# A change to a kernel

A Trainium2 kernel in raw Bass for eight cores. Each change is traced through the code before it is run; then its result is given, and at the end why.

## The inputs

From the reference program:

~~~python
kernel_name = 'mk_seq_postln_d1_jaxref_1024_0634b2'
def setup_inputs(seed: int = 0):
    np.random.seed(seed)
    _w = jnp.asarray
    def _L0_attn_setup():
        import jax, jax.numpy as jnp
        import numpy as np
        B, S, E, H, D = (2, 2048, 1024, 16, 64)
        key = jax.random.key(seed)
        ks = jax.random.split(key, 9)
        sc = 0.02
        return {'x': jax.random.normal(ks[0], (B, S, E), dtype=jnp.float32), 'Wq': jax.random.normal(ks[1], (H, E, D), dtype=jnp.float32) * sc, 'bq': jax.random.normal(ks[2], (H, D), dtype=jnp.float32) * sc, 'Wk': jax.random.normal(ks[3], (H, E, D), dtype=jnp.float32) * sc, 'bk': jax.random.normal(ks[4], (H, D), dtype=jnp.float32) * sc, 'Wv': jax.random.normal(ks[5], (H, E, D), dtype=jnp.float32) * sc, 'bv': jax.random.normal(ks[6], (H, D), dtype=jnp.float32) * sc, 'Wo': jax.random.normal(ks[7], (E, E), dtype=jnp.float32) * sc, 'bo': jax.random.normal(ks[8], (E,), dtype=jnp.float32) * sc}
    _L0_attn_in = _L0_attn_setup()
    def _L0_ffn_setup():
        import jax, jax.numpy as jnp
        import numpy as np
        DIM = 1024
        HIDDEN = 3072
        SCALE = 1.0 / 127.0
        def _dequant(w_int, dtype):
            return w_int.astype(dtype) * jnp.asarray(SCALE, dtype)
        key = jax.random.key(seed)
        k_x, k_g, k_u, k_d = jax.random.split(key, 4)
        x = jax.random.normal(k_x, (4, 2048, DIM), dtype=jnp.float32)
        w_gate = jax.random.randint(k_g, (HIDDEN, DIM), -127, 128, dtype=jnp.int32)
        w_up = jax.random.randint(k_u, (HIDDEN, DIM), -127, 128, dtype=jnp.int32)
        w_down = jax.random.randint(k_d, (DIM, HIDDEN), -127, 128, dtype=jnp.int32)
        return {'x': x, 'w_gate': w_gate, 'w_up': w_up, 'w_down': w_down}
    _L0_ffn_in = _L0_ffn_setup()
    _d = {
        "L0_attn_x": _L0_attn_in["x"],
        "L0_attn_Wq": _L0_attn_in["Wq"],
        "L0_attn_bq": _L0_attn_in["bq"],
        "L0_attn_Wk": _L0_attn_in["Wk"],
        "L0_attn_bk": _L0_attn_in["bk"],
        "L0_attn_Wv": _L0_attn_in["Wv"],
        "L0_attn_bv": _L0_attn_in["bv"],
        "L0_attn_Wo": _L0_attn_in["Wo"],
        "L0_attn_bo": _L0_attn_in["bo"],
        "L0_ffn_w_gate": _L0_ffn_in["w_gate"],
        "L0_ffn_w_up": _L0_ffn_in["w_up"],
        "L0_ffn_w_down": _L0_ffn_in["w_down"],
    }
    _x0 = _d["L0_attn_x"]
    _d["L0_attn_x"] = jax.random.normal(jax.random.fold_in(jax.random.key(seed), 1), (4, 4096, 1024), dtype=_x0.dtype)
    del _x0
    return _d
~~~

## The kernel

This version passes the check below. Parts that the changes do not touch are left out, as marked.

~~~python
import numpy as np
import ml_dtypes
from contextlib import ExitStack
import concourse.bass as bass
import concourse.mybir as mybir
from concourse.bass_utils import run_bass_kernel_spmd
F32 = mybir.dt.float32
BF16 = mybir.dt.bfloat16
I32 = mybir.dt.int32
AF = mybir.ActivationFunctionType
ALU = mybir.AluOpType
SEQ, EMB, NHEAD, DHEAD, HID = 4096, 1024, 16, 64, 3072
NPAIR, NEC, NHC = 8, 8, 24
NQ = 2048
NTC = SEQ // 128
SCALE = 0.125
FS2 = 1.0 / (127.0 * 127.0)
EPS = 1e-5
NSLOT = 7
LAG = 3
GAP = 1.5
NY2 = 4
SBUF0 = 16512
KB = 1024
class Plan:
    def __init__(self):
        self.tiles = []
        self.blocks = []
        self.block_tiles = []
        self.units = []
        self.unit_no = {}
        self.row_units = []
        self.pe = []
        self.act = []
        self.dve = []
        self.masked = {}
# ... lines 37 to 52 left out
    def _first_units(self):
        for i in range(8):
            self._unit('K', 0, i)
            self._unit('V', 0, 2 * i)
            self._unit('V', 0, 2 * i + 1)
            if i % 2:
                self._unit('Q', 0, i // 2)
            if 1 <= i <= 4:
                self._unit('V', 1, i - 1)
    def _attention(self):
        slots = self._slots()
        n = len(self.tiles)
        steps = []
        for k, (first, last) in enumerate(slots):
            steps += [(first + (last - first) * e / 8, k, e) for e in range(8)]
        norms, parts = {}, []
        for g in range(n + LAG):
            b4 = g - LAG
            if b4 >= 0 and b4 < n - LAG:
                self.pe.append(('PV', (b4, b4 % 2)))
            if g < n:
                self.pe.append(('S', g))
                self.act.append(('X', g))
                for qt in norms.pop(g - 2, ()):
                    self.act.append(('R', qt))
                    norms.setdefault(-g - 1, []).append(qt)
                self._steps(steps, g + 0.5, norms, g)
                if g - 1 in self.masked:
                    self.dve.append(('M', g - 1))
                if parts:
                    self.dve.append(('B', parts.pop(0)))
                for qt in norms.pop(-g, ()):
                    self.dve.append(('N', qt))
                if b4 >= 0:
                    if b4 < n - LAG:
                        self.pe.append(('PV', (b4, 1 - b4 % 2)))
                    self._block_end(b4, parts)
                self._steps(steps, g + 1, norms, g)
        self.dve.append(('M', n - 1))
        self._steps(steps, 2 * n, norms, n - 1)
        for some in norms.values():
            self.act.extend(('R', qt) for qt in some if ('R', qt) not in self.act)
            self.dve.extend(('N', qt) for qt in some)
        for qt in range(4):
            self._unit('T', qt)
        for g in range(n - LAG, n):
            self.pe.append(('PV', (g, g % 2)))
            self._unit('T', 4 + g - (n - LAG))
            self.pe.append(('PV', (g, 1 - g % 2)))
            self._block_end(g, parts)
        self._unit('T', 7)
    def _block_end(self, g, parts):
        p, t, _, _, _ = self.tiles[g]
        b = 4 * p + t
        if g == self.block_tiles[b][-1]:
            self.dve.append(('D', b))
            parts.extend((b, i) for i in range(4))
            if b == len(self.blocks) - 1:
                self.dve.extend(('B', x) for x in parts)
    def _steps(self, steps, now, norms, g):
        while steps and steps[0][0] < now:
            _, k, e = steps.pop(0)
            self.pe.append(('R', (k, e)))
            if e == 7 and k:
                no = self.row_units[k - 1]
                self.dve.append(('E', no))
                if self.units[no][0] == 'W' and self.units[no][2] == 1:
                    norms.setdefault(g, []).append(self.units[no][1])
    def _slots(self):
        def kq(p):
            return [('K', p, 0), ('K', p, 1), ('Q', p, 0), ('K', p, 2), ('K', p, 3), ('Q', p, 1),
                    ('K', p, 4), ('K', p, 5), ('Q', p, 2), ('K', p, 6), ('K', p, 7), ('Q', p, 3)]
        def v(g, first, last):
            return [('V', g, i) for i in range(first, last)]
        beside = [(0, 68, kq(1) + v(1, 4, 10)), (68, 136, v(1, 10, 16) + kq(2)),
                  (136, 204, kq(3) + v(2, 0, 6)), (204, 272, v(2, 6, 12) + kq(4)),
                  (272, 340, v(2, 12, 16) + kq(5) + v(3, 0, 2)), (340, 408, v(3, 2, 8) + kq(6)),
                  (408, 440, v(3, 8, 16)), (440, 476, kq(7)[:9]), (476, 490, kq(7)[9:]),
                  (492, 540, [('W', qt, half) for qt in range(8) for half in range(2)])]
        slots = []
        for first, last, units in beside:
            each = (last - first) / len(units)
            for i, unit in enumerate(units):
                self.row_units.append(self._new(*unit))
                slots.append((first + each * i, first + each * (i + 1) - GAP))
        slots.append((last, last + 1))
        return slots
    def _network(self):
        def waves(*ws):
            for w in ws:
                self.pe.append(('G', w))
                self.act.append(('G', w))
                self.dve.append(('H', w))
        waves(0, 1, 2)
        for qt in range(8, 16):
            self._unit('W', qt, 0)
            self._unit('W', qt, 1)
            self.act.append(('R', qt))
            waves(2 * qt - 13)
            self.dve.append(('N', qt))
            waves(2 * qt - 12)
            self._unit('T', qt)
        waves(*range(19, 48))
        for half in range(2):
            if half:
                waves(*range(48, 96))
            for qt in range(8 * half, 8 * half + 8):
                self._unit('Y', qt, 0)
                if qt % 8:
                    self.dve.append(('N', 16 + qt - 1))
                self._unit('Y', qt, 1)
                self.act.append(('R', 16 + qt))
            self.dve.append(('N', 16 + qt))
    def _new(self, *unit):
        self.unit_no[unit] = len(self.units)
        self.units.append(unit)
        return self.unit_no[unit]
    def _unit(self, *unit):
        u = self._new(*unit)
        self.pe.append(('U', u))
        self.dve.append(('E', u))
    def done(self, *unit):
        return self.unit_no[unit] + 1
def build():
# ... lines 177 to 188 left out
    ]:
        d[name] = nc.dram_tensor(name, list(shape), dt, kind="ExternalInput").ap()
    y = nc.dram_tensor('y', [NQ, EMB], F32, kind="ExternalOutput").ap()
    es.enter_context(nc.sbuf_tensor('arena', [128, 207 * KB], mybir.dt.uint8))
    def place(name, kb, shape, dt):
        return nc.alloc_sbuf_tensor_at(name, list(shape), dt, offset=SBUF0 + int(kb * KB))
    o_allT = place('o_allT', 0, [128, NPAIR, NQ], BF16)
    x1T = place('x1T', 0, [128, NEC, NQ], BF16)
    xT = place('xT', 32, [128, NEC, SEQ], BF16)
    x1 = place('x1', 32, [128, 16, EMB], BF16)
# ... lines 199 to 201 left out
    V2 = place('V2', 96, [128, 2, NTC, 2, 3, 64], BF16)
    wo_sb = place('wo_sb', 96, [128, NPAIR, EMB], BF16)
# ... lines 204 to 209 left out
    wq_sb = place('wq_sb', 168, [128, 2, NEC, 128], BF16)
    wk_sb = place('wk_sb', 172, [128, 2, NEC, 128], BF16)
    wv_sb = place('wv_sb', 176, [128, 2, NEC, 256], BF16)
    xq_sb = place('xq_sb', 176, [128, 2, EMB], F32)
    PT = place('PT', 184, [128, NSLOT, 2, 512], BF16)
# ... lines 215 to 218 left out
    ident = place('ident_sb', 206, [128, 128], BF16)
# ... lines 220 to 227 left out
    ps_s = [es.enter_context(nc.psum_tensor(f'ps_s{i}', [128, 2, 512], F32)) for i in range(2)]
    ps_u = [es.enter_context(nc.psum_tensor(f'ps_u{i}', [128, 512], F32)) for i in range(2)]
    ps_o = es.enter_context(nc.psum_tensor('ps_o', [128, 2, 512], F32))
    def own(ec, qt, part):
        return xT[part, ec, qt * 1024:(qt + 1) * 1024].rearrange("p (c k) -> p c k", k=128)[:, :, 0:64]
    def hslot(hc):
        return (hc + 8) % NHC
    plan = Plan()
    ntile = len(plan.tiles)
    def sem(name):
        return es.enter_context(nc.semaphore(name))
# ... lines 239 to 242 left out
    sem_xin = [sem(f'sem_xin{i}') for i in range(8)]
    sem_wk = [sem(f'sem_wk{i}') for i in range(2)]
    sem_wq = [sem(f'sem_wq{i}') for i in range(2)]
    sem_wv = [sem(f'sem_wv{i}') for i in range(2)]
    sem_wo = sem('sem_wo')
# ... lines 248 to 250 left out
    sem_unit = sem('sem_unit')
    sem_ev = sem('sem_ev')
    sem_s = sem('sem_s')
    sem_exp = sem('sem_exp')
    sem_mask = sem('sem_mask')
    sem_half = sem('sem_half')
    sem_pv = sem('sem_pv')
    sem_low = sem('sem_low')
    sem_o = sem('sem_o')
    sem_sum = sem('sem_sum')
    sem_rb = sem('sem_rb')
    sem_on = sem('sem_on')
# ... lines 263 to 267 left out
    sem_n = sem('sem_n')
# ... lines 269 to 275 left out
    with nc.Block() as block:
        @block.sync
        def _(sp):
            for name, dst in consts:
                sp.dma_start(dst[:], d[name]).then_inc(sem_const, 16)
            sp.dma_start(bv_sb[:], d['bv'][:, 0:2]).then_inc(sem_const, 16)
            for g in range(2, 4):
                sp.wait_ge(sem_ev, plan.done('V', g - 2, 15))
                sp.dma_start(bv_sb[:, g % 2], d['bv'][:, g]).then_inc(sem_bv[g % 2], 16)
            sp.wait_ge(sem_s, plan.block_tiles[4 * 6 + 3][-1] + 1)
            sp.dma_start(bo_sb[:], d['bo']).then_inc(sem_bo, 16)
            for qt in range(16):
                if qt < 2:
                    sp.wait_ge(sem_unit, plan.done('V', 3, 15))
                else:
                    sp.wait_ge(sem_ev, plan.done('W', qt - 2, 1))
                sp.dma_start(xq_sb[:, qt % 2], d['xq'][qt * 128:(qt + 1) * 128]).then_inc(
                    sem_xq[qt % 2], 16)
            for j in range(16):
                sp.wait_ge(sem_n, 16 + j + 1)
                sp.dma_start(y[j * 128:(j + 1) * 128], y2[:, j % NY2]).then_inc(sem_y[j % NY2], 16)
            for i in range(NY2):
                sp.wait_ge(sem_y[i], 16 * (16 // NY2))
        @block.gpsimd
        def _(pool):
            def load_qk(p):
                if p >= 2:
                    pool.wait_ge(sem_unit, plan.done('K', p - 2, 7))
                    pool.wait_ge(sem_unit, plan.done('Q', p - 2, 3))
                pool.dma_start(wk_sb[:, p % 2], d['wk'][p]).then_inc(sem_wk[p % 2], 16)
                pool.dma_start(wq_sb[:, p % 2], d['wq'][p]).then_inc(sem_wq[p % 2], 16)
            def load_v(g):
                if g >= 2:
                    pool.wait_ge(sem_unit, plan.done('V', g - 2, 15))
                pool.dma_start(wv_sb[:, g % 2], d['wv'][g]).then_inc(sem_wv[g % 2], 16)
            def load_x(b):
                pool.dma_start(xT[:, :, b * 512:(b + 1) * 512], d['x'][b]).then_inc(sem_xin[b], 16)
            def add_bias(qt):
                pool.wait_ge(sem_xq[qt % 2], 16 * (qt // 2 + 1))
                pool.tensor_add(xq_sb[:, qt % 2], xq_sb[:, qt % 2], bo_sb[:]).then_inc(sem_xqb, 1)
            def load_gu(i):
                if i >= 4:
                    pool.wait_ge(sem_u, 2 * (i - 3))
                hc = i % NHC
                pool.dma_start(wgb[:, i % 4], d['wg'][hc]).then_inc(sem_wgu[i % 4], 16)
                pool.dma_start(wub[:, i % 4], d['wu'][hc]).then_inc(sem_wgu[i % 4], 16)
            pool.dma_start(wk_sb[:, 0], d['wk'][0]).then_inc(sem_wk[0], 16)
            load_x(0)
            load_v(0)
            pool.memset(V2[:, :, :, :, 1, :], 1.0).then_inc(sem_set, 1)
            pool.memset(eps_sb[:], EPS).then_inc(sem_set, 1)
            load_x(1)
            load_v(1)
            pool.dma_start(wq_sb[:, 0], d['wq'][0]).then_inc(sem_wq[0], 16)
            for b in range(2, 8):
                load_x(b)
# ... lines 332 to 336 left out
            for p in range(4, NPAIR):
                load_qk(p)
            pool.wait_ge(sem_pv, plan.block_tiles[4 * 5 + 3][-1] + 1)
            pool.dma_start(wo_sb[:], d['wo']).then_inc(sem_wo, 16)
            pool.wait_ge(sem_bo, 16)
            add_bias(0)
            add_bias(1)
            pool.wait_ge(sem_unit, plan.done('K', 7, 7))
            pool.wait_ge(sem_unit, plan.done('Q', 7, 3))
            for i in range(4):
                load_gu(i)
            for qt in range(2, 10):
                add_bias(qt)
            for qt in range(10, 16):
                load_gu(qt - 6)
                add_bias(qt)
            pool.wait_ge(sem_pv, ntile)
            pool.wait_ge(sem_n, 16)
            for c in range(6):
                pool.dma_start(wd_sb[:, 4 * c:4 * c + 4],
# ... lines 357 to 359 left out
                load_gu(i)
        @block.tensor
        def _(pe):
            def project(unit, ps, e, rows, **where):
                kind, a, i = unit
                first = rows.start == 0
                if kind == 'K':
                    inst = pe.matmul(ps[:], wk_sb[rows, a % 2, e, :], xT[rows, e, i * 512:(i + 1) * 512],
                              start=(first and e == 0), stop=(e == 7), skip_group_check=True, **where)
                elif kind == 'Q':
                    inst = pe.matmul(ps[:].rearrange("p (c k) -> p c k", k=64), wq_sb[rows, a % 2, e, :],
                              own(e, i, rows), start=(first and e == 0), stop=(e == 7),
                              skip_group_check=True, **where)
                elif kind == 'V':
                    c, h = 2 * i + e // 4, e // 4
                    for ec in (2 * (e % 4), 2 * (e % 4) + 1):
                        inst = pe.matmul(ps[:, h * 256:(h + 1) * 256], xT[rows, ec, c * 128:(c + 1) * 128],
                                  wv_sb[rows, a % 2, ec, :], start=(first and h == 0 and ec == 0),
                                  stop=(ec == 7), skip_group_check=True, **where)
                else:
                    qt, half = a, i
                    inst = pe.matmul(ps[:], o_allT[rows, e, qt * 128:(qt + 1) * 128],
                              wo_sb[rows, e, half * 512:(half + 1) * 512],
                              start=(first and e == 0), stop=(e == 7), skip_group_check=True, **where)
                return inst
            def inputs(unit):
                kind, a, i = unit
                if kind == 'K':
                    pe.wait_ge(sem_wk[a % 2], 16 * (a // 2 + 1))
                    if a == 0:
                        pe.wait_ge(sem_xin[i], 16)
                elif kind == 'Q':
                    pe.wait_ge(sem_wq[a % 2], 16 * (a // 2 + 1))
                elif kind == 'V':
                    pe.wait_ge(sem_wv[a % 2], 16 * (a // 2 + 1))
                else:
                    pe.wait_ge(sem_wo, 16)
                    pe.wait_ge(sem_on, 2 * (4 * 7 + a // 4 + 1))
            def bank_free(no):
                if no >= 2:
                    pe.wait_ge(sem_ev, no - 1)
            def whole(no):
                bank_free(no)
                inputs(plan.units[no])
                for e in range(8):
                    inst = project(plan.units[no], ps_u[no % 2], e, slice(0, 128))
                return inst
            def slot_step(k, e):
                lower = plan.row_units[k] if k < len(plan.row_units) else None
                upper = plan.row_units[k - 1] if k else None
                if lower is not None:
                    if e == 0:
                        bank_free(lower)
                        inputs(plan.units[lower])
                    inst = project(plan.units[lower], ps_u[lower % 2], e, slice(0, 64),
                                   tile_position=(0, 0))
                    if e == 7:
                        inst.then_inc(sem_low, 1)
                if upper is not None:
                    if e == 0:
                        pe.wait_ge(sem_low, k)
                    inst = project(plan.units[upper], ps_u[upper % 2], e, slice(64, 128),
                                   tile_position=(64, 0))
                    if e == 7:
                        inst.then_inc(sem_unit, 1)
            def transposed(qt, ps):
                pe.wait_ge(sem_n, qt + 1)
                out = ps[:].bitcast(BF16).rearrange("p (e k) -> p e k", k=128)
                for ec in range(NEC):
                    inst = pe.transpose(out[:, ec, :], x1[:, qt, ec * 128:(ec + 1) * 128], ident[:])
                return inst
            def down(unit, ps):
                _, qt, half = unit
                if qt % 8 == 0 and half == 0:
                    pe.wait_ge(sem_h, 48 * (qt // 8 + 1))
                    pe.wait_ge(sem_wd, 16 * 6)
                for hc in range(NHC):
                    inst = pe.matmul(ps[:], hT[:, hslot(hc), (qt % 8) * 128:(qt % 8 + 1) * 128],
                                     wd_sb[:, hc, half * 512:(half + 1) * 512],
                                     start=(hc == 0), stop=(hc == NHC - 1))
                return inst
            def scores(g):
                p, t, pieces, _, place = plan.tiles[g]
                if place == 0:
                    pe.wait_ge(sem_ev, plan.done('K', p, 2 * t + 1))
                    pe.wait_ge(sem_ev, plan.done('Q', p, t))
                if g >= 2:
                    pe.wait_ge(sem_exp, g - 1)
                for kc, c0, n in pieces:
                    for h in range(2):
                        r = slice(64 * h, 64 * h + 64)
                        inst = pe.matmul(ps_s[g % 2][:, h, c0:c0 + n],
                                         K2T[r, p % 2, kc * 128:(kc + 1) * 128],
                                         Q2T[r, p % 2, (t + 1) * 512 - n:(t + 1) * 512],
                                         start=True, stop=True, tile_position=(64 * h, 0))
                inst.then_inc(sem_s, 1)
            def products(g, second):
                p, t, pieces, _, place = plan.tiles[g]
                b = 4 * p + t
                first_pass = second == g % 2
                if first_pass:
                    if place == 0:
                        pe.wait_ge(sem_ev, plan.done('V', p // 2, 4 * t + 3))
                        if b:
                            pe.wait_ge(sem_o, b)
                    if g in plan.masked:
                        pe.wait_ge(sem_mask, plan.masked[g] + 1)
                    else:
                        pe.wait_ge(sem_exp, g + 1)
                else:
                    pe.wait_ge(sem_half, g + 1)
                for kc, c0, n in pieces:
                    for r0, h in ((0, second), (64, 1 - second)):
                        rows = slice(r0, r0 + 64)
                        v = V2[rows, (p // 2) % 2, kc, p % 2, h:h + 2, :]
                        inst = pe.matmul(ps_o[:, h, 512 - n:512], v.rearrange("k s d -> k (s d)"), PT[rows, g % NSLOT, h, c0:c0 + n],
                                         start=(first_pass and place == 0),
                                         stop=(g == plan.block_tiles[b][-1] and not first_pass),
                                         tile_position=(r0, 0), skip_group_check=True)
                inst.then_inc(sem_half if first_pass else sem_pv, 1)
            def wave(w):
                i, half = w // 2, w % 2
                bank, hc = ps_s[w % 2], i % NHC
                q1 = (w // 48) * 1024 + half * 512
                if w < 2:
                    pe.wait_ge(sem_exp, ntile - 1 + w)
                if half == 0:
                    pe.wait_ge(sem_wgu[i % 4], 32 * (i // 4 + 1))
                if hc == 0:
                    pe.wait_ge(sem_ev, plan.done('T', q1 // 128 + 3))
                if w >= 2:
                    pe.wait_ge(sem_silu, w - 1)
                for ec in range(NEC):
                    inst = pe.matmul(bank[:, 0, :], wgb[:, i % 4, ec, :], x1T[:, ec, q1:q1 + 512],
                                     start=(ec == 0), stop=(ec == NEC - 1))
                inst.then_inc(sem_g, 1)
                if w >= 2:
                    pe.wait_ge(sem_h, w - 1)
                for ec in range(NEC):
                    inst = pe.matmul(bank[:, 1, :], wub[:, i % 4, ec, :], x1T[:, ec, q1:q1 + 512],
                                     start=(ec == 0), stop=(ec == NEC - 1))
                inst.then_inc(sem_u, 1)
            pe.wait_ge(sem_const, 16 * (len(consts) + 1))
            pe.wait_ge(sem_set, 2)
            for what, no in plan.pe:
                if what == 'U':
                    unit, ps = plan.units[no], ps_u[no % 2]
                    if unit[0] == 'T':
                        bank_free(no)
                        inst = transposed(unit[1], ps)
                    elif unit[0] == 'Y':
                        bank_free(no)
                        inst = down(unit, ps)
                    else:
                        inst = whole(no)
                    inst.then_inc(sem_unit, 1)
                elif what == 'R':
                    slot_step(*no)
                elif what == 'S':
                    scores(no)
                elif what == 'PV':
                    products(*no)
                else:
                    wave(no)
        @block.scalar
        def _(act):
            act.wait_ge(sem_set, 2)
            for what, no in plan.act:
                if what == 'X':
                    cols = plan.tiles[no][3]
                    act.wait_ge(sem_s, no + 1)
                    if no >= NSLOT:
                        act.wait_ge(sem_pv, no - NSLOT + 1)
                    act.activation(PT[:, no % NSLOT, :, 0:cols], ps_s[no % 2][:, :, 0:cols], AF.Exp,
                                   scale=SCALE).then_inc(sem_exp, 1)
                elif what == 'R':
                    act.wait_ge(sem_mv, no + 1)
                    act.activation(ln_sb[:, no % 2], mv[:, no % 2, 1:2], AF.Ln,
                                   bias=eps_sb[:]).then_inc(sem_ln, 1)
                    act.wait_ge(sem_ln, no + 1)
                    act.activation(rs[:, no % 2], ln_sb[:, no % 2], AF.Exp,
                                   scale=-0.5).then_inc(sem_rs, 1)
                else:
                    act.wait_ge(sem_g, no + 1)
                    if no >= 2:
                        act.wait_ge(sem_h, no - 1)
                    act.activation(gs[:, no % 2], ps_s[no % 2][:, 0, :], AF.Silu,
                                   scale=1.0 / 127.0).then_inc(sem_silu, 1)
        @block.vector
        def _(dve):
            def project(unit, ps):
                kind, a, i = unit
                if kind == 'K':
                    dve.tensor_scalar(K2T[:, a % 2, i * 512:(i + 1) * 512], ps[:],
                                      bk_sb[:, a:a + 1], None, ALU.add).then_inc(sem_ev, 1)
                elif kind == 'Q':
                    dve.tensor_scalar(Q2T[:, a % 2, i * 512:(i + 1) * 512], ps[:],
                                      bq_sb[:, a:a + 1], None, ALU.add).then_inc(sem_ev, 1)
                else:
                    bias = bv_sb[:, a % 2].rearrange("p (s d) -> p s d", d=64)
                    if i == 0 and a >= 2:
                        dve.wait_ge(sem_bv[a % 2], 16)
                    src = ps[:].rearrange("p (c s d) -> p c s d", c=2, d=64)
                    for pair in range(2):
                        f = slice(2 * pair, 2 * pair + 2)
                        inst = dve.tensor_add(
                            V2[:, a % 2, 2 * i:2 * i + 2, pair, 0:3:2, :], src[:, :, f, :],
                            bias[:, f, :].unsqueeze(1).broadcast_to([128, 2, 2, 64]))
                    inst.then_inc(sem_ev, 1)
            def normalised(b, part):
                p, t = plan.blocks[b]
                low, high = slice(0, 64), slice(64, 128)
                if part == 0:
                    dve.wait_ge(sem_o, b + 1)
                    if b:
                        dve.wait_ge(sem_on, 2 * b)
                    dve.tensor_copy(rb_sb[low, :], o_sb[high, 0, :]).then_inc(sem_sum, 1)
                    dve.tensor_copy(rb_sb[high, :], o_sb[low, 1, :]).then_inc(sem_sum, 1)
# ... lines 578 to 581 left out
                else:
                    dve.wait_ge(sem_rb, 2 * (b + 1))
                    for h, rows in enumerate((low, high)):
                        dve.tensor_mul(o_allT[rows, p, t * 512:(t + 1) * 512], o_sb[rows, h, :],
                                       rb_sb[rows, :]).then_inc(sem_on, 1)
            def statistics(row, half, norm):
                dve.bn_stats(st[:, norm % 2, half, :], row).then_inc(sem_bn, 1)
                if half == 1:
                    dve.wait_ge(sem_bn, 2 * norm + 2)
                    dve.bn_aggr(mv[:, norm % 2, :], st[:, norm % 2]).then_inc(sem_mv, 1)
            def rows_out(unit, ps, no):
                _, qt, half = unit
                cols = slice(half * 512, (half + 1) * 512)
                if half == 0:
                    dve.wait_ge(sem_xqb, qt + 1)
                    if qt >= 2:
                        dve.wait_ge(sem_n, qt - 1)
                dve.tensor_add(y1[:, qt % 2, cols], ps[:], xq_sb[:, qt % 2, cols]).then_inc(sem_ev, 1)
                dve.wait_ge(sem_ev, no + 1)
                statistics(y1[:, qt % 2, cols], half, qt)
            def down(unit, ps, no):
                _, qt, half = unit
                cols = slice(half * 512, (half + 1) * 512)
                if half == 0 and qt >= NY2:
                    dve.wait_ge(sem_y[qt % NY2], 16 * (qt // NY2))
                dve.scalar_tensor_tensor(y2[:, qt % NY2, cols], ps[:], FS2, x1[:, qt, cols],
                                         ALU.mult, ALU.add).then_inc(sem_ev, 1)
                dve.wait_ge(sem_ev, no + 1)
                statistics(y2[:, qt % NY2, cols], half, 16 + qt)
            dve.wait_ge(sem_const, 16 * (len(consts) + 1))
            for what, no in plan.dve:
                if what == 'E':
                    unit, ps = plan.units[no], ps_u[no % 2]
                    dve.wait_ge(sem_unit, no + 1)
                    if unit[0] == 'W':
                        rows_out(unit, ps, no)
                    elif unit[0] == 'T':
                        qt = unit[1]
                        dve.tensor_copy(x1T[:, :, qt * 128:(qt + 1) * 128],
                                        ps[:].bitcast(BF16).rearrange("p (e k) -> p e k", k=128)
                                        ).then_inc(sem_ev, 1)
                    elif unit[0] == 'Y':
                        down(unit, ps, no)
                    else:
                        project(unit, ps)
                elif what == 'M':
                    dve.wait_ge(sem_exp, no + 1)
                    for kc, c0, n in plan.tiles[no][2]:
                        part = PT[:, no % NSLOT, :, c0:c0 + 64]
                        inst = dve.tensor_mul(part, part,
                                              mask_sb[:].unsqueeze(1).broadcast_to([128, 2, 64]))
                    inst.then_inc(sem_mask, 1)
                elif what == 'D':
                    dve.wait_ge(sem_pv, plan.block_tiles[no][-1] + 1)
                    if no:
                        dve.wait_ge(sem_on, 2 * no)
                    dve.tensor_copy(o_sb[:], ps_o[:]).then_inc(sem_o, 1)
                elif what == 'B':
                    normalised(*no)
                elif what == 'N':
# ... lines 642 to 646 left out
                    dve.tensor_scalar(dst, src, mv[:, no % 2, 0:1], rs[:, no % 2],
                                      ALU.subtract, ALU.mult).then_inc(sem_n, 1)
                else:
                    q0 = (no % 2) * 512
                    dve.wait_ge(sem_u, no + 1)
                    dve.wait_ge(sem_silu, no + 1)
                    if no == 48:
                        dve.wait_ge(sem_unit, plan.done('Y', 7, 1))
                    dve.tensor_mul(hT[:, hslot((no // 2) % NHC), q0:q0 + 512], ps_s[no % 2][:, 1, :],
                                   gs[:, no % 2]).then_inc(sem_h, 1)
# ... lines 657 to 671 left out
    def qk_tiles(W):
        fm = np.ascontiguousarray(np.transpose(W, (1, 0, 2)).reshape(EMB, EMB))
        out = np.empty((NPAIR, 128, NEC, 128), np.float32)
        for p in range(NPAIR):
            blk = fm[:, 128 * p:128 * (p + 1)]
            out[p] = blk.reshape(NEC, 128, 128).transpose(1, 0, 2)
        return np.ascontiguousarray(out)
# ... lines 679 to 697 left out
def own_rows(r):
    return np.concatenate([np.arange(128 * c + 64 * r, 128 * c + 64 * r + 64) for c in range(NTC)])
def _key_order(r):
    own = np.arange(64 * r, 64 * r + 64)
    return np.concatenate([own, (own + 64) % 128])
def _mask(r):
    keys, rows = _key_order(r), np.arange(64 * r, 64 * r + 64)
    return np.ascontiguousarray((keys[:, None] <= rows[None, :]).astype(ml_dtypes.bfloat16))
# ... lines 706 to 726 left out
~~~

## The check

Each version is built for the chip and then run in the instruction-level simulator with its race detector on. The run must end, and the outputs must be finite and agree with the reference within bounds. A version can fail by a data race, a semaphore race, a deadlock, NaN or inf, wrong values, a read of memory that it has not written, or a refusal by the build. The simulator fills memory that was never written with NaN and refuses most reads of bytes that still belong to an earlier tile.

## Change 1, to the kernel above

~~~diff
--- before.py
+++ after.py
@@ -18,7 +18,6 @@
 EPS = 1e-5
 NSLOT = 7
 LAG = 3
-GAP = 1.5
 NY2 = 4
 SBUF0 = 16512
 KB = 1024
@@ -29,7 +28,6 @@
         self.block_tiles = []
         self.units = []
         self.unit_no = {}
-        self.row_units = []
         self.pe = []
         self.act = []
         self.dve = []
@@ -60,83 +58,88 @@
             if 1 <= i <= 4:
                 self._unit('V', 1, i - 1)
     def _attention(self):
-        slots = self._slots()
+        steps = self._beside()
         n = len(self.tiles)
-        steps = []
-        for k, (first, last) in enumerate(slots):
-            steps += [(first + (last - first) * e / 8, k, e) for e in range(8)]
         norms, parts = {}, []
-        for g in range(n + LAG):
-            b4 = g - LAG
-            if b4 >= 0 and b4 < n - LAG:
-                self.pe.append(('PV', (b4, b4 % 2)))
-            if g < n:
-                self.pe.append(('S', g))
-                self.act.append(('X', g))
-                for qt in norms.pop(g - 2, ()):
+        nxt = 0
+        for g in range(0, n, 2):
+            for m in (g, g + 1):
+                self.pe.append(('S', m))
+                self.act.append(('X', m))
+                for qt in norms.pop(m - 4, ()):
                     self.act.append(('R', qt))
-                    norms.setdefault(-g - 1, []).append(qt)
-                self._steps(steps, g + 0.5, norms, g)
-                if g - 1 in self.masked:
-                    self.dve.append(('M', g - 1))
+                    norms.setdefault(-m - 2, []).append(qt)
+            self._steps(steps, g + 2, norms, g)
+            for m in (g - 2, g - 1):
+                if m in self.masked:
+                    self.dve.append(('M', m))
                 if parts:
                     self.dve.append(('B', parts.pop(0)))
-                for qt in norms.pop(-g, ()):
+                for qt in norms.pop(-m - 2, ()):
                     self.dve.append(('N', qt))
-                if b4 >= 0:
-                    if b4 < n - LAG:
-                        self.pe.append(('PV', (b4, 1 - b4 % 2)))
-                    self._block_end(b4, parts)
-                self._steps(steps, g + 1, norms, g)
-        self.dve.append(('M', n - 1))
-        self._steps(steps, 2 * n, norms, n - 1)
-        for some in norms.values():
-            self.act.extend(('R', qt) for qt in some if ('R', qt) not in self.act)
+            ended = False
+            while nxt <= g + 1 - LAG and not ended:
+                self.pe.append(('PV', nxt))
+                ended = self._block_end(nxt, parts)
+                nxt += 1
+        self._steps(steps, n, norms, n)
+        for m in (n - 2, n - 1):
+            self.dve.append(('M', m))
+        for m, some in norms.items():
+            if m >= 0:
+                self.act.extend(('R', qt) for qt in some)
             self.dve.extend(('N', qt) for qt in some)
-        for qt in range(4):
-            self._unit('T', qt)
-        for g in range(n - LAG, n):
-            self.pe.append(('PV', (g, g % 2)))
-            self._unit('T', 4 + g - (n - LAG))
-            self.pe.append(('PV', (g, 1 - g % 2)))
-            self._block_end(g, parts)
+        self._unit('W', 8, 0)
+        self._unit('W', 8, 1)
         self._unit('T', 7)
+        for m in range(nxt, n):
+            self.pe.append(('PV', m))
+            self._block_end(m, parts)
     def _block_end(self, g, parts):
         p, t, _, _, _ = self.tiles[g]
         b = 4 * p + t
-        if g == self.block_tiles[b][-1]:
-            self.dve.append(('D', b))
-            parts.extend((b, i) for i in range(4))
-            if b == len(self.blocks) - 1:
-                self.dve.extend(('B', x) for x in parts)
+        if g != self.block_tiles[b][-1]:
+            return False
+        self.dve.append(('D', b))
+        parts.extend((b, i) for i in range(4))
+        if b == len(self.blocks) - 1:
+            self.dve.extend(('B', x) for x in parts)
+        return True
     def _steps(self, steps, now, norms, g):
         while steps and steps[0][0] < now:
-            _, k, e = steps.pop(0)
-            self.pe.append(('R', (k, e)))
-            if e == 7 and k:
-                no = self.row_units[k - 1]
+            _, unit, e = steps.pop(0)
+            if e == 0:
+                self._new(*unit)
+            no = self.unit_no[unit]
+            self.pe.append(('U', no, e, e))
+            if e == 7:
                 self.dve.append(('E', no))
-                if self.units[no][0] == 'W' and self.units[no][2] == 1:
-                    norms.setdefault(g, []).append(self.units[no][1])
-    def _slots(self):
+                if unit[0] == 'W' and unit[2] == 1:
+                    norms.setdefault(g, []).append(unit[1])
+    def _beside(self):
         def kq(p):
             return [('K', p, 0), ('K', p, 1), ('Q', p, 0), ('K', p, 2), ('K', p, 3), ('Q', p, 1),
                     ('K', p, 4), ('K', p, 5), ('Q', p, 2), ('K', p, 6), ('K', p, 7), ('Q', p, 3)]
         def v(g, first, last):
             return [('V', g, i) for i in range(first, last)]
+        def rows(qts):
+            out = []
+            for qt in qts:
+                out += [('W', qt, 0), ('W', qt, 1)]
+                if qt:
+                    out.append(('T', qt - 1))
+            return out
         beside = [(0, 68, kq(1) + v(1, 4, 10)), (68, 136, v(1, 10, 16) + kq(2)),
                   (136, 204, kq(3) + v(2, 0, 6)), (204, 272, v(2, 6, 12) + kq(4)),
                   (272, 340, v(2, 12, 16) + kq(5) + v(3, 0, 2)), (340, 408, v(3, 2, 8) + kq(6)),
-                  (408, 440, v(3, 8, 16)), (440, 476, kq(7)[:9]), (476, 490, kq(7)[9:]),
-                  (492, 540, [('W', qt, half) for qt in range(8) for half in range(2)])]
-        slots = []
+                  (408, 440, v(3, 8, 16)), (440, 476, kq(7)[:9]), (476, 492, kq(7)[9:]),
+                  (494, 544, rows(range(8)))]
+        steps = []
         for first, last, units in beside:
             each = (last - first) / len(units)
             for i, unit in enumerate(units):
-                self.row_units.append(self._new(*unit))
-                slots.append((first + each * i, first + each * (i + 1) - GAP))
-        slots.append((last, last + 1))
-        return slots
+                steps += [(first + each * (i + e / 8), unit, e) for e in range(8)]
+        return steps
     def _network(self):
         def waves(*ws):
             for w in ws:
@@ -144,14 +147,19 @@
                 self.act.append(('G', w))
                 self.dve.append(('H', w))
         waves(0, 1, 2)
-        for qt in range(8, 16):
+        self.act.append(('R', 8))
+        self.dve.append(('N', 8))
+        for qt in range(9, 16):
             self._unit('W', qt, 0)
             self._unit('W', qt, 1)
             self.act.append(('R', qt))
-            waves(2 * qt - 13)
+            waves(2 * qt - 15)
             self.dve.append(('N', qt))
-            waves(2 * qt - 12)
-            self._unit('T', qt)
+            self._unit('T', qt - 1)
+            waves(2 * qt - 14)
+        waves(17)
+        self._unit('T', 15)
+        waves(18)
         waves(*range(19, 48))
         for half in range(2):
             if half:
@@ -169,7 +177,7 @@
         return self.unit_no[unit]
     def _unit(self, *unit):
         u = self._new(*unit)
-        self.pe.append(('U', u))
+        self.pe.append(('U', u, 0, 7))
         self.dve.append(('E', u))
     def done(self, *unit):
         return self.unit_no[unit] + 1
@@ -228,8 +236,8 @@
     ps_s = [es.enter_context(nc.psum_tensor(f'ps_s{i}', [128, 2, 512], F32)) for i in range(2)]
     ps_u = [es.enter_context(nc.psum_tensor(f'ps_u{i}', [128, 512], F32)) for i in range(2)]
     ps_o = es.enter_context(nc.psum_tensor('ps_o', [128, 2, 512], F32))
-    def own(ec, qt, part):
-        return xT[part, ec, qt * 1024:(qt + 1) * 1024].rearrange("p (c k) -> p c k", k=128)[:, :, 0:64]
+    def own(ec, qt):
+        return xT[:, ec, qt * 1024:(qt + 1) * 1024].rearrange("p (c k) -> p c k", k=128)[:, :, 0:64]
     def hslot(hc):
         return (hc + 8) % NHC
     plan = Plan()
@@ -253,9 +261,7 @@
     sem_s = sem('sem_s')
     sem_exp = sem('sem_exp')
     sem_mask = sem('sem_mask')
-    sem_half = sem('sem_half')
     sem_pv = sem('sem_pv')
-    sem_low = sem('sem_low')
     sem_o = sem('sem_o')
     sem_sum = sem('sem_sum')
     sem_rb = sem('sem_rb')
@@ -360,74 +366,42 @@
                 load_gu(i)
         @block.tensor
         def _(pe):
-            def project(unit, ps, e, rows, **where):
+            def project(unit, ps, e):
                 kind, a, i = unit
-                first = rows.start == 0
+                if e == 0:
+                    if kind == 'K':
+                        pe.wait_ge(sem_wk[a % 2], 16 * (a // 2 + 1))
+                        if a == 0:
+                            pe.wait_ge(sem_xin[i], 16)
+                    elif kind == 'Q':
+                        pe.wait_ge(sem_wq[a % 2], 16 * (a // 2 + 1))
+                    elif kind == 'V':
+                        pe.wait_ge(sem_wv[a % 2], 16 * (a // 2 + 1))
+                    else:
+                        pe.wait_ge(sem_wo, 16)
+                        pe.wait_ge(sem_on, 2 * (4 * 7 + a // 4 + 1))
                 if kind == 'K':
-                    inst = pe.matmul(ps[:], wk_sb[rows, a % 2, e, :], xT[rows, e, i * 512:(i + 1) * 512],
-                              start=(first and e == 0), stop=(e == 7), skip_group_check=True, **where)
+                    inst = pe.matmul(ps[:], wk_sb[:, a % 2, e, :], xT[:, e, i * 512:(i + 1) * 512],
+                                     start=(e == 0), stop=(e == 7))
                 elif kind == 'Q':
-                    inst = pe.matmul(ps[:].rearrange("p (c k) -> p c k", k=64), wq_sb[rows, a % 2, e, :],
-                              own(e, i, rows), start=(first and e == 0), stop=(e == 7),
-                              skip_group_check=True, **where)
+                    inst = pe.matmul(ps[:].rearrange("p (c k) -> p c k", k=64), wq_sb[:, a % 2, e, :],
+                                     own(e, i), start=(e == 0), stop=(e == 7))
                 elif kind == 'V':
                     c, h = 2 * i + e // 4, e // 4
                     for ec in (2 * (e % 4), 2 * (e % 4) + 1):
-                        inst = pe.matmul(ps[:, h * 256:(h + 1) * 256], xT[rows, ec, c * 128:(c + 1) * 128],
-                                  wv_sb[rows, a % 2, ec, :], start=(first and h == 0 and ec == 0),
-                                  stop=(ec == 7), skip_group_check=True, **where)
+                        inst = pe.matmul(ps[:, h * 256:(h + 1) * 256], xT[:, ec, c * 128:(c + 1) * 128],
+                                         wv_sb[:, a % 2, ec, :], start=(ec == 0), stop=(ec == 7))
                 else:
                     qt, half = a, i
-                    inst = pe.matmul(ps[:], o_allT[rows, e, qt * 128:(qt + 1) * 128],
-                              wo_sb[rows, e, half * 512:(half + 1) * 512],
-                              start=(first and e == 0), stop=(e == 7), skip_group_check=True, **where)
+                    inst = pe.matmul(ps[:], o_allT[:, e, qt * 128:(qt + 1) * 128],
+                                     wo_sb[:, e, half * 512:(half + 1) * 512],
+                                     start=(e == 0), stop=(e == 7))
                 return inst
-            def inputs(unit):
-                kind, a, i = unit
-                if kind == 'K':
-                    pe.wait_ge(sem_wk[a % 2], 16 * (a // 2 + 1))
-                    if a == 0:
-                        pe.wait_ge(sem_xin[i], 16)
-                elif kind == 'Q':
-                    pe.wait_ge(sem_wq[a % 2], 16 * (a // 2 + 1))
-                elif kind == 'V':
-                    pe.wait_ge(sem_wv[a % 2], 16 * (a // 2 + 1))
-                else:
-                    pe.wait_ge(sem_wo, 16)
-                    pe.wait_ge(sem_on, 2 * (4 * 7 + a // 4 + 1))
-            def bank_free(no):
-                if no >= 2:
-                    pe.wait_ge(sem_ev, no - 1)
-            def whole(no):
-                bank_free(no)
-                inputs(plan.units[no])
-                for e in range(8):
-                    inst = project(plan.units[no], ps_u[no % 2], e, slice(0, 128))
-                return inst
-            def slot_step(k, e):
-                lower = plan.row_units[k] if k < len(plan.row_units) else None
-                upper = plan.row_units[k - 1] if k else None
-                if lower is not None:
-                    if e == 0:
-                        bank_free(lower)
-                        inputs(plan.units[lower])
-                    inst = project(plan.units[lower], ps_u[lower % 2], e, slice(0, 64),
-                                   tile_position=(0, 0))
-                    if e == 7:
-                        inst.then_inc(sem_low, 1)
-                if upper is not None:
-                    if e == 0:
-                        pe.wait_ge(sem_low, k)
-                    inst = project(plan.units[upper], ps_u[upper % 2], e, slice(64, 128),
-                                   tile_position=(64, 0))
-                    if e == 7:
-                        inst.then_inc(sem_unit, 1)
-            def transposed(qt, ps):
-                pe.wait_ge(sem_n, qt + 1)
+            def transposed(qt, ps, e):
+                if e == 0:
+                    pe.wait_ge(sem_n, qt + 1)
                 out = ps[:].bitcast(BF16).rearrange("p (e k) -> p e k", k=128)
-                for ec in range(NEC):
-                    inst = pe.transpose(out[:, ec, :], x1[:, qt, ec * 128:(ec + 1) * 128], ident[:])
-                return inst
+                return pe.transpose(out[:, e, :], x1[:, qt, e * 128:(e + 1) * 128], ident[:])
             def down(unit, ps):
                 _, qt, half = unit
                 if qt % 8 == 0 and half == 0:
@@ -453,30 +427,24 @@
                                          Q2T[r, p % 2, (t + 1) * 512 - n:(t + 1) * 512],
                                          start=True, stop=True, tile_position=(64 * h, 0))
                 inst.then_inc(sem_s, 1)
-            def products(g, second):
+            def products(g):
                 p, t, pieces, _, place = plan.tiles[g]
                 b = 4 * p + t
-                first_pass = second == g % 2
-                if first_pass:
-                    if place == 0:
-                        pe.wait_ge(sem_ev, plan.done('V', p // 2, 4 * t + 3))
-                        if b:
-                            pe.wait_ge(sem_o, b)
-                    if g in plan.masked:
-                        pe.wait_ge(sem_mask, plan.masked[g] + 1)
-                    else:
-                        pe.wait_ge(sem_exp, g + 1)
-                else:
-                    pe.wait_ge(sem_half, g + 1)
+                if place == 0:
+                    pe.wait_ge(sem_ev, plan.done('V', p // 2, 4 * t + 3))
+                    if b:
+                        pe.wait_ge(sem_o, b)
+                if g in plan.masked:
+                    pe.wait_ge(sem_mask, plan.masked[g] + 1)
+                else:
+                    pe.wait_ge(sem_exp, g + 1)
                 for kc, c0, n in pieces:
-                    for r0, h in ((0, second), (64, 1 - second)):
-                        rows = slice(r0, r0 + 64)
-                        v = V2[rows, (p // 2) % 2, kc, p % 2, h:h + 2, :]
-                        inst = pe.matmul(ps_o[:, h, 512 - n:512], v.rearrange("k s d -> k (s d)"), PT[rows, g % NSLOT, h, c0:c0 + n],
-                                         start=(first_pass and place == 0),
-                                         stop=(g == plan.block_tiles[b][-1] and not first_pass),
-                                         tile_position=(r0, 0), skip_group_check=True)
-                inst.then_inc(sem_half if first_pass else sem_pv, 1)
+                    for h in range(2):
+                        v = V2[:, (p // 2) % 2, kc, p % 2, h:h + 2, :]
+                        inst = pe.matmul(ps_o[:, h, 512 - n:512], v.rearrange("k s d -> k (s d)"),
+                                         PT[:, g % NSLOT, h, c0:c0 + n], start=(place == 0),
+                                         stop=(g == plan.block_tiles[b][-1]), skip_group_check=True)
+                inst.then_inc(sem_pv, 1)
             def wave(w):
                 i, half = w // 2, w % 2
                 bank, hc = ps_s[w % 2], i % NHC
@@ -501,24 +469,25 @@
                 inst.then_inc(sem_u, 1)
             pe.wait_ge(sem_const, 16 * (len(consts) + 1))
             pe.wait_ge(sem_set, 2)
-            for what, no in plan.pe:
+            for what, no, *span in plan.pe:
                 if what == 'U':
                     unit, ps = plan.units[no], ps_u[no % 2]
-                    if unit[0] == 'T':
-                        bank_free(no)
-                        inst = transposed(unit[1], ps)
-                    elif unit[0] == 'Y':
-                        bank_free(no)
+                    if span[0] == 0 and no >= 2:
+                        pe.wait_ge(sem_ev, no - 1)
+                    if unit[0] == 'Y':
                         inst = down(unit, ps)
                     else:
-                        inst = whole(no)
-                    inst.then_inc(sem_unit, 1)
-                elif what == 'R':
-                    slot_step(*no)
+                        for e in range(span[0], span[1] + 1):
+                            if unit[0] == 'T':
+                                inst = transposed(unit[1], ps, e)
+                            else:
+                                inst = project(unit, ps, e)
+                    if span[1] == 7:
+                        inst.then_inc(sem_unit, 1)
                 elif what == 'S':
                     scores(no)
                 elif what == 'PV':
-                    products(*no)
+                    products(no)
                 else:
                     wave(no)
         @block.scalar
~~~

### Trace

1. The diff in order.
- Constants and `Plan.__init__`: `GAP` and `row_units` go.
- `_attention`: two tiles per trip, `S`, `X`, unit steps, `M`, `B`, `N`, then whole `PV` entries; a new tail with W8 and T7.
- `_block_end` returns a flag. `_steps` creates units at e=0 and emits `('U', no, e, e)`.
- `_beside` replaces `_slots`: T(0..6) join the W units in (494, 544).
- `_network`: W8 is gone from it, T is one later, waves are renumbered.
- `_unit` carries the span 0..7; `own` loses `part`.
- `sem_half` and `sem_low` go.
- PE `project`, `transposed`, `products` and the dispatch use 128 rows; banks `ps_u`, `ps_o`; semaphores `sem_unit`, `sem_ev`, `sem_n`, `sem_mask`, `sem_pv`.

2. Tile count. Part of `__init__` is left out, but the spans (0,68) to (476,544) give 68 tiles per pair. Causal counting agrees: block t has 8t full chunks, and eight diagonal chunks of 512, 448, ..., 64 columns, which fill 5 tiles. So it has 8t+5 tiles, and 5+13+21+29 = 68. n = 544, even, so `(g, g + 1)` never passes 543. Pair 7 blocks are 476..480, 481..493, 494..514, 515..543.

3. Removed semaphores. `sem_half` was incremented and waited only in `products`; `sem_low` only in `slot_step`. Both users go together. Were they guarding row tiles that still exist? The projections and products now use all 128 rows, so no two row tiles share their bank. `scores` keeps two row tiles, but h=0 and h=1 lie in different 2 KiB banks of `ps_s`. The Trainium skill's PSUM page forbids only different row tiles in the same bank. Closed.

4. Accumulation. In `V`, h=0 runs ec 0..7 to its end before h=1 issues `start=(ec == 0)` in the same bank. By the PSUM page that start clears the written bits and leaves the data, and the h=0 group adds nothing later. In `products`, place 0 starts h=0 and h=1 in separate banks, and its first piece covers 512 columns. The skill's tensor page states that matmuls start and complete in program order. Closed.

5. PT slots and the PV lag. Trip g issues PV up to g-2. A block end stops the loop, leaving at most one extra PV, and blocks have at least 5 tiles, so the next trip catches up. X(g+1) waits `sem_pv` >= g-5, which is PV(g-6). Even after a stop in trip g-2, PV(g-5) has been issued. First trips: g=0 and g=2 issue only PV(0) by g=2. X(7), in trip 6, needs PV(0). Closed.

6. Masks. Trip g emits M(g-2), M(g-1) on DVE, and PE then issues PV up to g-2. The E entries ahead of M wait on units that PE issues before PV, so K, Q and V units make no cycle. Closed for those kinds.

7. W inputs. W(0,0) begins at 494 and waits `sem_on` >= 58, block 28. D(28) enters in trip 482 (PV(480)), with B parts two per trip after it. W(4,0) is index 11, at 517.9, and needs block 29, whose D enters in trip 496. Parts of `normalised` are left out, but the printed else branch makes both `sem_on` increments. Closed.

8. x1T against o_allT. Both lie at offset 0. The T(qt) eviction overwrites columns qt*128..., which only W(qt, 0) and W(qt, 1) still need. DVE waits for `sem_unit` of both before E(T qt). Closed for memory.

9. Does N(qt) always precede E(T qt) on DVE? PE has `if e == 0: pe.wait_ge(sem_n, qt + 1)`. DVE's E entry has `dve.wait_ge(sem_unit, no + 1)`, and T's increment comes at `span[1] == 7`. An E(T) ahead of its N would therefore block.
The last list has 2 + 7*3 = 23 units, each = 50/23 = 2.1739. For q >= 1, W(q,1) has index 3q and T(q), q <= 6, has index 3q+4. From the last W step (3q+0.875) to T's first is 6.79 tiles, and to T's last step 8.70. If W ends in trip g1, R enters at m=g1+4 and N enters DVE in trip g1+6. E(T) enters no earlier than trip g1+8. Closed for q = 1..6.

10. q = 0 is irregular: `if qt:` gives unit 0 no T, so W(0,1) has index 1 and T(0) index 4.
- W(0,1), e=7: 494 + 1.875*2.1739 = 498.076. Trip 496 takes steps below 498, so trip 498 takes it: `norms[498] = [0]`.
- Trip 502, m=502: `norms.pop(m - 4)` pops 498, ACT gets R(0), and `norms[-504] = [0]`.
- T(0), e=0: 494 + 8.696 = 502.696, below 504, so PE gets it in trip 502.
- T(0), e=7: 494 + 4.875*2.1739 = 504.598, not below 504, so trip 504 (below 506) takes it. `_steps` appends `('E', T0)` to DVE.
- Trip 504 then runs `for m in (g - 2, g - 1)`; m=502 pops key -504 and appends `('N', 0)`, after E(T0).

11. Can `sem_n` reach 1 otherwise? Its printed increment is on the `N` operation's `tensor_scalar`, and (N,0) is the first N. Lines 642-646 are left out, but they belong to the same N branch and cannot run ahead of E(T0) on DVE. The order is fixed in `plan.dve`, which DVE walks in sequence. PE stands at T(0) e=0 on `sem_n >= 1`; DVE stands at E(T0) on T(0)'s `sem_unit`; N(0) lies behind that E. ACT's R(0) cannot make N(0) overtake. The cycle holds on every schedule.

12. Remaining places. T(6) starts at 541.83 in trip 540. N(6) enters DVE in the same trip, and E(T6) only in trip 542, so that pair is sound. R(7) is left over at key 540 and goes out in the tail before T(7). The tail order is W8, T7, then the remaining PV. Network waves run 0,1,2, then 3..16 over qt=9..15, then 17, T15, 18, 19..47, with none missing. N(8) precedes T(8), and T(15) precedes wave 49. Closed.

13. Weighing. No earlier race, space growth or illegal operand appeared in the printed lines. The one fault is the T(0)/N(0) order in trip 504, certain rather than timing-dependent: PE waits for the normalised row block 0, while DVE waits for its transpose before normalising it. The forecast is a deadlock.

Verdict before the run: it deadlocks (chance of passing: 3 in 100).

### Result

The version deadlocked.

~~~text
DeadlockException: Deadlock detected!
simulate(): machine quiescent with 5 timeline(s) still parked — deadlock:
  Core 0: PE waits for DVE, DVE waits for PE.
  Core 0: PE is stuck at I-6046 (EventSemaphore, just before kernel.py:404): sem_n (Sem142) is 0 and must be >= 1. DVE I-12642 (TensorScalarPtr, kernel.py:616) would add 1, but comes 3 instructions after I-12639, where DVE is stuck; 31 more instructions would add to it.
  Core 0: DVE is stuck at I-12639 (EventSemaphore, just before kernel.py:589): sem_unit (Sem127) is 164 and must be >= 165. PE I-6066 (Matmult, kernel.py:404) would add 1, but comes 20 instructions after I-6046, where PE is stuck; 75 more instructions would add to it.
  Core 0: ACT is stuck at I-10890 (EventSemaphore, just before kernel.py:502): sem_s (Sem129) is 504 and must be >= 505. PE I-6060 (Matmult, kernel.py:425) would add 1, but comes 14 instructions after I-6046, where PE is stuck; 39 more instructions would add to it.
  Core 0: SP is stuck at I-98 (EventSemaphore, just before kernel.py:298): sem_ev (Sem128) is 164 and must be >= 167. DVE I-12640 (TensorCopy, kernel.py:589) would add 1, but comes 1 instruction after I-12639, where DVE is stuck; 75 more instructions would add to it.
  Core 0: PL is stuck at I-225 (EventSemaphore, just before kernel.py:321): sem_xq0 (Sem125) is 32 and must be >= 48. SP I-99 (DMACopy, kernel.py:298) would add 16, but comes 1 instruction after I-98, where SP is stuck; 5 more instructions would add to it.
~~~

## Trying a fix

Step 10 found it: PE's I-6046 is T(0)'s `sem_n` >= 1, and DVE's I-12639 is E(T0)'s `sem_unit` >= 165, since T(0) is unit 164. I-12642 is N(0). A repair must append N(0) before `_steps` appends that E.

~~~diff
--- before.py
+++ after.py
@@ -67,4 +67,6 @@
                 self.pe.append(('S', m))
                 self.act.append(('X', m))
+                for qt in norms.pop(-m, ()):
+                    self.dve.append(('N', qt))
                 for qt in norms.pop(m - 4, ()):
                     self.act.append(('R', qt))
@@ -76,6 +78,4 @@
                 if parts:
                     self.dve.append(('B', parts.pop(0)))
-                for qt in norms.pop(-m - 2, ()):
-                    self.dve.append(('N', qt))
             ended = False
             while nxt <= g + 1 - LAG and not ended:
~~~

N keeps its trip but moves ahead of that trip's unit evictions. N(0) then precedes E(T0) in trip 504, and needs only R(0), queued after X(502) in trip 502, before PE stalls. No block end falls in trip 502, so no D blocks DVE. W(2,0) and later evictions still follow their N entries. The remaining risk is a hidden fault in the tail or network, reached for the first time here. Chance of passing: 86 in 100.

The patched version passed the check.

The patched version passed in the simulator and was not run on a chip. That N(0) needs only R(0) rests partly on lines 642-646, which are left out. The patch cures the fault by queue order and keeps the change's two-tile trips. The two hunks, tested together, form one move. It applies to every N queued inside the trips, so DVE now takes N before unrelated M, B and unit evictions of its trip, a little more order than T(0) alone needs. The network already queues each N before its T.

## Why change 1 failed

The deciding rule is in the code: each engine walks its list in order, so an entry that feeds another engine may not stand behind an entry that waits for that engine's later work. Before the change, `_attention` appended the remaining `N` entries first and only then called `_unit('T', qt)` for the first eight row blocks, so every T followed its N on DVE. Placing T by fractional times took that away. A chip would hang as well (not run).

The trace in hindsight. The forecast was right. Step 10 decided it, by computing that the first row block is irregular: `if qt:` leaves only two units between W(0,1) and T(0) in the list, against three between W(q,1) and T(q) for q = 1 to 6. Step 11 closed the cycle, and both hold. Steps 2, 4, 7 and 11 touched left-out lines: the tile count and the first pieces from `__init__`, the `sem_on` path in `normalised`, and lines of the N branch. The result settles the last, since the reported `sem_n` increment lies behind DVE's wait. `sem_s` at 504 also agrees with a stop in trip 502, and with the 40 increments that the message leaves to come it gives the 544 tiles of step 2. The patched version's pass supports the first pieces and the `sem_on` path in the simulator only.

To carry over. When units and their dependent work are placed in static queues by fractional times and fixed delays, compute each irregular unit by hand, such as the first. Where a consumer's entry and the entry that its producer waits on stand in one queue, check that the consumer's comes after.
